# A change to a kernel

A Trainium2 kernel in raw Bass. Each change is traced through the code before it is run; then its result is given, and at the end why.

## The inputs

From the reference program:

~~~python
kernel_name = 'mk_conv_preact_d4_conv_nchw384_r2_9b6290'
~~~

The reference program's inputs, by name, type and shape:

~~~text
x: float32 [16, 192, 32, 32]
L0_conv_w_large: float32 [192, 1, 13, 13]
L0_conv_w_small: float32 [192, 1, 3, 3]
L0_conv_g_l: float32 [192]
L0_conv_b_l: float32 [192]
L0_conv_m_l: float32 [192]
L0_conv_v_l: float32 [192]
L0_conv_g_s: float32 [192]
L0_conv_b_s: float32 [192]
L0_conv_m_s: float32 [192]
L0_conv_v_s: float32 [192]
L0_conv_g_i: float32 [192]
L0_conv_b_i: float32 [192]
L0_conv_m_i: float32 [192]
L0_conv_v_i: float32 [192]
L1_conv_w_qkv: float32 [576, 192]
L1_conv_b_qkv: float32 [576]
L1_conv_w_proj: float32 [192, 192]
L1_conv_b_proj: float32 [192]
L1_conv_bias_table: float32 [49, 6]
L2_conv_W_proj: float32 [416, 192]
L2_conv_b_proj: float32 [416]
L2_conv_A_log: float32 [192, 16]
L2_conv_D: float32 [192]
L2_conv_dt_bias: float32 [192]
L2_conv_W_out: float32 [192, 192]
L2_conv_b_out: float32 [192]
L3_conv_W_proj: float32 [416, 192]
L3_conv_b_proj: float32 [416]
L3_conv_A_log: float32 [192, 16]
L3_conv_D: float32 [192]
L3_conv_dt_bias: float32 [192]
L3_conv_W_out: float32 [192, 192]
L3_conv_b_out: float32 [192]
~~~

## The kernel

This version passes the check below. Parts that the changes do not touch are left out, as marked.

~~~python
import numpy as np
from contextlib import ExitStack
import concourse.bass as bass
from concourse import mybir
F32 = mybir.dt.float32
BF16 = mybir.dt.bfloat16
ALU = mybir.AluOpType
ACT = mybir.ActivationFunctionType
AX = mybir.AxisListType
TAPS, STRIP, STRIPS, IMAGES = 13, 4, 8, 16
ROWS_PER_WINDOW, WINDOWS = 4, 4
J = 16
STEP, QUAD, QUADS = 12, 4, 3
GROUP_CH = 6
# ... lines 15 to 20 stand in the diff
        self.first = isinstance(it, int) and it == 0 and s == 0
    def count(self, per_step, more):
        return self.it * (2 * per_step) + (self.s * per_step + more)
    def channel(self, more):
        return self.it * (2 * STEP) + (self.s * STEP + more)
def conv_layer(nc, tag, x_src, x_dst, w, consts):
    ctx = ExitStack()
    with ctx:
        sb = lambda name, shape, dt=F32: ctx.enter_context(nc.sbuf_tensor(f"{tag}_{name}", shape, dt))
        ps = lambda name, shape: ctx.enter_context(nc.psum_tensor(f"{tag}_{name}", shape, F32))
        sem = lambda name: ctx.enter_context(nc.semaphore(f"{tag}_{name}"))
        PIX = STRIP * 32
        TAP_ROWS = ROWS_PER_WINDOW * TAPS
        COLS = (STRIPS + 3) * IMAGES
        KERNEL = 192 * J
        x = sb("x", [128, 192, PIX])
        toeplitz = [sb(f"toeplitz{i}", [128, STEP, 32, J]) for i in range(2)]
        xn = sb("xn", [128, 2, STEP, PIX])
        strips_t = [sb(f"strips_t{i}", [128, QUAD, COLS]) for i in range(2)]
        w_hi_mid = sb("w_hi_mid", [KT, 192, J], BF16)
        w_low = sb("w_low", [KT, 192, J], BF16)
        select = sb("select", [KT, 32, 128], BF16)
        shift_all = sb("shift_all", [128, 192])
        ident = sb("ident", [128, 128])
        strip_avg = sb("strip_avg", [128, 128])
        stats = sb("stats", [128, 4, 2, 6])
        moments = sb("moments", [128, 4, 2])
        g_mom = sb("g_mom", [128, 4, 2])
        var_eps = sb("var_eps", [128, 4])
        rstd = sb("rstd", [128, 4])
        shift = sb("shift", [128, 4])
# ... lines 52 to 69 stand in the diff
        norm_step, averaged, rstd_made, xn_made = sem("norm_step"), sem("averaged"), sem("rstd_made"), sem("xn_made")
        shifted = sem("shifted")
        stats_seen = sem("stats_seen")
        transposed, strips_made = sem("transposed"), sem("strips_made")
        t_filled, t_drained = sem("t_filled"), sem("t_drained")
        conv_done, added = sem("conv_done"), sem("added")
        PAIRS_OF_STEPS = STEPS // 2
        src = x_src.rearrange("b c h w -> b c (h w)")
        dst = x_dst.rearrange("b c h w -> b c (h w)")
        N_CONSTS = 13
        def schedule(eng, step):
            for s in range(2):
                step(Step(0, s))
            with eng.Fori(1, PAIRS_OF_STEPS - 1) as it:
                for s in range(2):
# ... lines 85 to 90 stand in the diff
            return not is_step(k, STEPS - 1)
        def has_next_pair(k):
            return not (isinstance(k.it, int) and k.it == PAIRS_OF_STEPS - 1)
        def channels(k, first, n):
            c0 = k.channel(first)
            return slice(c0, c0 + n) if isinstance(c0, int) else bass.ds(c0, n)
# ... lines 97 to 108 stand in the diff
                def load(first_pair):
                    for strip in range(STRIPS):
                        c0 = first_pair * (2 * STEP)
                        sl = slice(c0, c0 + 2 * STEP) if isinstance(c0, int) else bass.ds(c0, 2 * STEP)
                        sp.dma_start(x[IMAGES * strip:IMAGES * (strip + 1), sl, :],
                                     src[:, sl, PIX * strip:PIX * (strip + 1)]).then_inc(x_loaded, 16)
                def store(pair):
                    sp.wait_ge(added, pair * (2 * QUADS) + 2 * QUADS)
                    c0 = pair * (2 * STEP)
                    sl = slice(c0, c0 + 2 * STEP) if isinstance(c0, int) else bass.ds(c0, 2 * STEP)
                    for strip in range(STRIPS):
                        sp.dma_start(dst[:, sl, PIX * strip:PIX * (strip + 1)],
                                     x[IMAGES * strip:IMAGES * (strip + 1), sl, :]).then_inc(stored, 16)
                sp.wait_ge(power_made, 2)
# ... lines 123 to 130 stand in the diff
                    store(pair)
                sp.wait_ge(stored, 16 * STRIPS * PAIRS_OF_STEPS)
            @block.tensor
            def _(pe):
                def average(pair):
                    pe.wait_ge(norm_step, pair * 8 + 4)
                    nc.tensor.matmul(out_ps[:, 1, 0:8], strip_avg[:, :], moments[:].rearrange("p a b -> p (a b)"),
                                     start=True, stop=True).then_inc(averaged, 1)
                def transposes(k, q):
                    half, quad = (k.s, q) if q < QUADS else (1 - k.s, 0)
                    slot = (QUADS * k.s + q) % 2
                    if quad == 0:
                        pe.wait_ge(xn_made, k.count(1, 1 if q == 0 else 2))
                    if not (isinstance(k.it, int) and k.it == 0 and QUADS * k.s + q < 2):
                        pe.wait_ge(strips_made, k.count(QUADS, q - 1))
                    for i in range(QUAD):
                        last = nc.tensor.transpose(tr_ps[:, slot, PIX * i:PIX * (i + 1)],
                                                   xn[:, half, QUAD * quad + i, :], ident[:, :])
                    last.then_inc(transposed, 1)
                def build(k, fills):
                    for i in fills:
                        unit = i % 2
                        if k is None:
                            if i >= 2:
                                pe.wait_ge(t_drained, i - 1)
                            cs = slice(0, STEP)
                        else:
                            pe.wait_ge(t_drained, k.count(T_FILLS, T_FILLS + i - 1))
                            cs = channels(k, STEP, STEP)
                        for xi in range(X_PER_FILL):
                            for part, t in enumerate((w_hi_mid, w_low)):
                                last = nc.tensor.matmul(t_ps[:, unit, xi, 0:192],
                                                        select[:, X_PER_FILL * i + xi, :], t[:, cs, :],
                                                        start=(part == 0), stop=(part == 1))
                        last.then_inc(t_filled, 1)
                def convolve(k, q):
                    slot = (QUADS * k.s + q) % 2
                    if q == 0:
                        pe.wait_ge(t_drained, k.count(T_FILLS, T_FILLS))
                    pe.wait_ge(strips_made, k.count(QUADS, q + 1))
                    if not (isinstance(k.it, int) and k.it == 0 and QUADS * k.s + q < 2):
                        pe.wait_ge(added, k.count(QUADS, q - 1))
                    for i in range(QUAD):
                        for o in range(WINDOWS):
                            first = 4 * (WINDOWS - 1 - o)
                            last = nc.tensor.matmul(out_ps[:, slot, PIX * i:PIX * (i + 1)],
                                                    strips_t[slot][:, i, IMAGES * o:IMAGES * o + 128],
                                                    toeplitz[k.s][:, QUAD * q + i, :, first:first + 4],
                                                    start=(o == 0), stop=(o == WINDOWS - 1))
# ... lines 180 to 185 stand in the diff
                            build(k, range(3 * q, min(3 * q + 3, T_FILLS)))
                        if k.s == 0 and q == 1 and has_next_pair(k):
                            if not k.first:
                                pe.wait_ge(added, k.count(QUADS, 0))
                            average(k.it + 1)
                            pe.wait_ge(norm_step, k.it * 8 + 13)
                        convolve(k, q)
                pe.wait_ge(consts_loaded, 16 * N_CONSTS)
                average(0)
                pe.wait_ge(weights_made, 1)
                build(None, range(T_FILLS))
                transposes(Step(0, 0), 0)
                schedule(pe, step)
            @block.scalar
            def _(act):
                def evacuate(k, i):
                    buf = 0 if k is None else 1 - k.s
                    act.wait_ge(t_filled, i + 1 if k is None else k.count(T_FILLS, T_FILLS + i + 1))
                    if k is not None and i == 0 and not k.first:
                        act.wait_ge(conv_done, k.count(QUADS, 0))
                    nc.scalar.activation(
                        toeplitz[buf][:, :, X_PER_FILL * i:X_PER_FILL * (i + 1), :].rearrange("p c x j -> p x c j"),
                        t_ps[:, i % 2, :, 0:192].rearrange("p x (c j) -> p x c j", j=J),
# ... lines 209 to 216 left out
            @block.vector
            def _(dve):
                def norm_stats(pair, cs):
                    dve.wait_ge(x_loaded, pair * (16 * STRIPS) + 16 * STRIPS)
                    for g in range(4):
                        for half in range(2):
                            last = nc.vector.bn_stats(stats[:, g, half, :],
                                                      x[:, cs(GROUP_CH * g + 3 * half, 3), :].rearrange("p c x -> p (c x)"))
                    last.then_inc(norm_step, 1)
                    dve.wait_ge(norm_step, pair * 8 + 1)
                    dve.sem_inc(stats_seen, 1)
                    for g in range(4):
                        last = nc.vector.bn_aggr(moments[:, g, :], stats[:, g, :, :].rearrange("p a b -> p (a b)"))
                    last.then_inc(norm_step, 1)
                    dve.wait_ge(norm_step, pair * 8 + 2)
                    nc.vector.tensor_tensor(g_mom[:, :, 0], moments[:, :, 0], moments[:, :, 0], ALU.mult).then_inc(norm_step, 1)
                    dve.wait_ge(norm_step, pair * 8 + 3)
                    nc.vector.tensor_tensor(moments[:, :, 1], moments[:, :, 1], g_mom[:, :, 0], ALU.add).then_inc(norm_step, 1)
                def norm_finish(pair):
                    dve.wait_ge(averaged, pair + 1)
                    nc.vector.tensor_copy(g_mom[:].rearrange("p a b -> p (a b)"), out_ps[:, 1, 0:8]).then_inc(norm_step, 1)
                    dve.wait_ge(norm_step, pair * 8 + 5)
                    nc.vector.tensor_tensor(var_eps[:, :], g_mom[:, :, 0], g_mom[:, :, 0], ALU.mult).then_inc(norm_step, 1)
                    dve.wait_ge(norm_step, pair * 8 + 6)
                    nc.vector.scalar_tensor_tensor(var_eps[:, :], g_mom[:, :, 1], 1e-5, var_eps[:, :],
                                                   ALU.add, ALU.subtract).then_inc(norm_step, 1)
                    dve.wait_ge(rstd_made, pair + 1)
                    nc.vector.scalar_tensor_tensor(shift[:, :], g_mom[:, :, 0], -1.0, rstd[:, :],
                                                   ALU.mult, ALU.mult).then_inc(norm_step, 1)
                    dve.wait_ge(norm_step, pair * 8 + 8)
                def normalise(pair, half, cs):
                    for g in range(2):
                        gg = 2 * half + g
                        last = nc.vector.tensor_scalar(
                            xn[:, half, GROUP_CH * g:GROUP_CH * (g + 1), :].rearrange("p c x -> p (c x)"),
                            x[:, cs(GROUP_CH * gg, GROUP_CH), :].rearrange("p c x -> p (c x)"),
                            rstd[:, gg:gg + 1], shift[:, gg:gg + 1], ALU.mult, ALU.add)
                    last.then_inc(xn_made, 1)
                def strips(k, q):
                    slot = (QUADS * k.s + q) % 2
                    dve.wait_ge(transposed, k.count(QUADS, q + 1))
                    if not (isinstance(k.it, int) and k.it == 0 and QUADS * k.s + q < 2):
                        dve.wait_ge(conv_done, k.count(QUADS, q - 1))
                    t = tr_ps[:, slot, :].rearrange("p (c m) -> p c m", c=QUAD)
                    nc.vector.tensor_copy(strips_t[slot][0:64, :, 2 * IMAGES:2 * IMAGES + 128], t[64:128, :, :])
                    nc.vector.tensor_copy(strips_t[slot][64:128, :, IMAGES:IMAGES + 128], t[0:64, :, :]).then_inc(strips_made, 1)
                def add(k, q):
                    slot = (QUADS * k.s + q) % 2
                    dve.wait_ge(conv_done, k.count(QUADS, q + 1))
# ... lines 266 to 268 left out
                    nc.vector.tensor_tensor(view, out_ps[:, slot, :].rearrange("p (c x y) -> p c y x", c=QUAD, y=STRIP),
                                            view, ALU.add).then_inc(added, 1)
                def in_pair(k, pairs_on):
                    c0 = k.it * (2 * STEP) + 2 * STEP * pairs_on
                    return lambda a, n: slice(c0 + a, c0 + a + n) if isinstance(c0, int) else bass.ds(c0 + a, n)
                def step(k):
                    nxt = in_pair(k, 1)
                    for q in range(QUADS):
                        if q + 1 < QUADS or has_next(k):
                            strips(k, q + 1)
                        if not (k.first and q == 0):
                            add(k, q - 1)
                        if not has_next_pair(k):
                            continue
                        if k.s == 0 and q == 0:
                            norm_stats(k.it + 1, nxt)
                        if k.s == 0 and q == 1:
                            norm_finish(k.it + 1)
                        if k.s == 1 and q == 0:
# ... lines 288 to 340 stand in the diff
                strips(Step(0, 0), 0)
                schedule(dve, step)
                add(Step(PAIRS_OF_STEPS - 1, 1), 2)
            @block.gpsimd
            def _(pool):
                def power(pair):
                    pool.wait_ge(norm_step, pair * 8 + 7)
# ... lines 348 to 359 stand in the diff
                nc.gpsimd.tensor_tensor(variances[:, :], variances[:, :], minus_half[0:96, :], ALU.pow).then_inc(power_made, 1)
                power(0)
                schedule(pool, step)
class Batch:
    def __init__(self, it, s):
        self.it, self.s = it, s
        self.first = isinstance(it, int) and it == 0 and s == 0
    def count(self, per_batch, more):
        return self.it * (2 * per_batch) + (self.s * per_batch + more)
CHUNK = 96
S_STEPS, S_RING, U_RING = 12, 4, 3
S_WINDOWS = 2 * S_STEPS
# ... lines 372 to 386 left out
FIRST_FILLS = ["norm", "de.0", "de.1", "de.2", "bc", "bt", "x.0", "x.1", "dx.0", "x.2", "dx.1", "dx.2"]
MAIN_FILLS = flat(fill_order(False, False))
EARLY = len(MAIN_FILLS) - len(flat(fill_order(True, False)))
class Fill:
    def __init__(self, it, per_pair, offset):
        self.number = it * per_pair + offset
# ... lines 393 to 397 left out
def ssm_layers(nc, x_src, x_dst, w2, w3, consts, images):
# ... lines 399 to 402 left out
    with ctx:
        sb = lambda name, shape, dt=F32: ctx.enter_context(nc.sbuf_tensor(f"{tag}_{name}", shape, dt))
        ps = lambda name, shape: ctx.enter_context(nc.psum_tensor(f"{tag}_{name}", shape, F32))
        sem = lambda name: ctx.enter_context(nc.semaphore(f"{tag}_{name}"))
        C, L, HALF = CHUNK, 1024, 512
# ... lines 408 to 410 left out
        xn = sb("xn", [C + 1, 2, 2, HALF])
# ... lines 412 to 453 left out
        x_loaded = sem("x_loaded")
# ... lines 455 to 497 left out
        def fill(n, name):
# ... lines 499 to 502 left out
            offset = len(FIRST_FILLS) - (0 if host.first else EARLY) + host.s * per
            return Fill(host.it, 2 * per, offset + flat(slots(host)).index(name))
        def ring(kind, i):
            return USES.index((kind, i)) % U_RING
        def await_place(eng, n, kind, i):
            use = USES.index((kind, i)) - U_RING
            if use < 0:
                if not n.first:
                    eng.wait_ge(scanned, n.count(SCANS, 2 * use + 2))
            elif USES[use][0] == "u":
                eng.wait_ge(scanned, n.count(SCANS, 2 * USES[use][1] + 2))
            elif n.first:
                eng.wait_ge(scanned, n.count(SCANS, 2 * USES[use - U_RING][1] + 2))
            else:
                eng.wait_ge(out_taken, before(n).count(3, USES[use][1] + 1))
# ... lines 518 to 520 left out
        def await_fill(eng, f):
            eng.wait_ge(filled, f.number + 1)
        def await_drained(eng, f):
            eng.wait_ge(drained, f.number + 1)
        def schedule(eng, prologue, early, late, tail):
# ... lines 526 to 532 left out
            for layer in range(2):
# ... lines 534 to 538 left out
                if last > first:
                    with eng.Fori(first, last) as it:
# ... lines 541 to 555 left out
        with nc.Block() as block:
            @block.sync
            def _(sp):
                def load(n):
                    sp.dma_start(x[:, :, :], image(sources, n).rearrange("(c p) h w -> p c (h w)", p=C)).then_inc(x_loaded, 16)
# ... lines 561 to 574 left out
                def load_c(n, q):
                    if not n.first:
                        sp.wait_ge(c_applied, n.count(S_STEPS, q - 3))
                    for par in range(2):
                        rows = c_dram[n.s].rearrange("(q i a) t -> q a i t", i=2, a=2)[q, par]
                        sp.dma_start(c_rep[64 * par:64 * par + 64, 2 * q:2 * q + 2, :],
                                     rows[None, :, :].to_broadcast([64, 2, L])).then_inc(c_loaded[q], 16)
                def load_delta(n, db):
                    sp.wait_ge(delta_made, n.count(3, db + 1))
                    if db == 2 and not n.first:
                        sp.sem_inc(delta_seen, 1)
                        sp.wait_ge(decay_made, n.count(TILES_S, 0))
                        sp.sem_inc(rep_free, 1)
# ... lines 588 to 591 left out
                def prologue(n):
                    load(n)
# ... lines 594 to 601 left out
                    sp.dma_start(xn[C:C + 1, :, :, :], consts["ones"]).then_inc(consts_loaded, 16)
                    sp.wait_ge(xn_made, 1)
                    load(after(n))
# ... lines 605 to 618 left out
                def late(n):
# ... lines 620 to 622 left out
                    if not is_last(n) and not is_last(m):
                        sp.wait_ge(xn_made, m.count(1, 1))
                        load(after(m))
# ... lines 626 to 628 left out
                    if not is_last(n):
# ... lines 630 to 632 left out
                        sp.sem_inc(c_store_seen, 1)
                        load_c(m, 0)
                        sp.wait_ge(decay_made, n.count(TILES_S, 16))
                        sp.sem_inc(rep_free, 1)
# ... lines 637 to 642 left out
            @block.tensor
            def _(pe):
                def fill_u(n, w):
# ... lines 646 to 651 left out
                    if not (n.first and w < U_RING):
                        await_place(pe, n, "u", w)
                        pe.sem_inc(window_free, 1)
                    for c in range(8):
                        k, g = divmod(c, 2)
                        for r in (2 * win, 2 * win + 1):
                            rows = slice(32 * r, 32 * r + 32)
                            for par in range(2):
                                at = 256 * g + 64 * k
                                made = nc.tensor.matmul(u_ps[64 * par:64 * par + 64, ring("u", w), r - 2 * win, at:at + 64],
                                                        dx_t[rows, n.s, db, k, 64 * g:64 * g + 64],
                                                        b_diag[rows, npq, c, par, :], start=True, stop=True)
                                if c == 7:
                                    made.then_inc(u_filled, 1)
# ... lines 666 to 682 left out
                def project(n, wt, db):
                    pe.wait_ge(xn_made, n.count(1, 1))
                    for ci in range(2):
                        for g in range(2):
                            last = nc.tensor.matmul(scratch[64 * g:64 * g + 64, :], wt[n.layer][:, ci, 64 * db:64 * db + 64],
                                                    xn[:, ci, g, :], start=(ci == 0), stop=(ci == 1))
                    last.then_inc(filled, 1)
                def project_bc(n):
                    pe.wait_ge(xn_made, n.count(1, 1))
                    for ci in range(2):
                        for i in range(4):
                            which, g = divmod(i, 2)
                            last = nc.tensor.matmul(scratch[32 * i:32 * i + 32, :], w_bc[n.layer][:, ci, 32 * which:32 * which + 32],
                                                    xn[:, ci, g, :], start=(ci == 0), stop=(ci == 1))
                    last.then_inc(filled, 1)
                def turn_b(n):
                    pe.wait_ge(bc_kept, n.count(1, 1))
                    pe.sem_inc(rows_seen, 1)
# ... lines 701 to 709 left out
                def project_out(host, n, q):
# ... lines 711 to 716 left out
                    pe.sem_inc(window_free, 1)
                    for db in range(3):
                        for g in range(2):
                            for e in range(2):
                                rows = slice(64 * g, 64 * g + 64)
# ... lines 722 to 775 left out
            @block.scalar
            def _(act):
                def exps(n, s):
# ... lines 779 to 781 left out
                    for npi in range(2):
# ... lines 783 to 785 left out
                        nc.scalar.activation(decay[:, 2 * (s % 2) + npi, :], delta_rep[:, db, :], ACT.Exp,
                                             scale=a_neg[:, n.layer, col:col + 1]).then_inc(decay_made, 1)
# ... lines 788 to 790 left out
                def take_norm(n):
# ... lines 792 to 794 left out
                    nc.scalar.activation(g_neg_mean[:, :], scratch[0:C, 0:2], ACT.Copy, scale=-1.0).then_inc(norm_step, 1)
# ... lines 796 to 801 left out
                    for ci in range(2):
                        last = nc.scalar.activation(var_eps[:, ci:ci + 1], g_mean_sq[:, ci:ci + 1], ACT.Identity,
                                                    scale=-1.0, bias=g_sq_eps[:, ci:ci + 1])
                    last.then_inc(norm_step, 1)
                def normalise(n):
                    act.wait_ge(shift_made, n.count(1, 1))
                    for ci in range(2):
                        for g in range(2):
                            last = nc.scalar.activation(by_lane(xn[0:C, ci, g, :]), of_half(x[:, ci, :], g), ACT.Identity,
                                                        scale=rstd[:, ci:ci + 1], bias=shift[:, ci:ci + 1])
                    last.then_inc(xn_made, 1)
                def take_delta(n, db):
# ... lines 814 to 821 left out
                    nc.scalar.activation(delta[:, db, :], delta[:, db, :], ACT.Exp, scale=-1.0).then_inc(soft_step, 1)
# ... lines 823 to 834 left out
                def take_x(n, db):
                    f = fill(n, f"x.{db}")
                    await_fill(act, f)
                    nc.scalar.activation(in_order(y_sb[:, n.s, db, :]), by_lane(scratch[:, :]), ACT.Copy,
                                         scale=d_skip[n.layer][:, db:db + 1])
# ... lines 840 to 915 left out
            @block.vector
            def _(dve):
                def scan(n, s, win, npi):
# ... lines 919 to 927 left out
                    t = slice(win * HALF, (win + 1) * HALF)
                    u = u_ps[:, ring("u", 2 * s + win), :, :].rearrange("p r (t n) -> p n (r t)", n=2)[:, npi]
                    start = 0.0 if win == 0 else h[:, s % S_RING, npi, HALF - 1:HALF]
                    nc.vector.tensor_tensor_scan(h[:, s % S_RING, npi, t], decay[:, 2 * (s % 2) + npi, t], u, start,
                                                 ALU.mult, ALU.add).then_inc(scanned, 1)
                def channel_stats(n, ci):
                    if ci == 0:
                        dve.wait_ge(x_loaded, n.count(16, 16))
# ... lines 936 to 938 left out
                def channel_moments(n):
                    dve.wait_ge(stats_made, n.count(4, 4))
                    dve.sem_inc(stats_seen, 1)
# ... lines 942 to 944 left out
                def diagonals(n, npq):
# ... lines 946 to 948 left out
                    b = b[:, :, None, :].to_broadcast([128, 16, 32, 2])
                    m = lane[:, :].rearrange("p (j i) -> p j i", i=2)[:, None, :, :].to_broadcast([128, 16, 32, 2])
                    nc.vector.tensor_tensor(b_diag[:, npq].rearrange("p c a (j i) -> p (c a) j i", i=2), b, m,
                                            ALU.mult).then_inc(diag_made, 1)
                def keep_y(n, db):
                    dve.wait_ge(y_summed, n.count(S_STEPS, 4 * db + 4))
                    nc.vector.tensor_tensor(y_sb[:, n.s, db, :], y_ps[:, :], y_sb[:, n.s, db, :], ALU.add).then_inc(y_kept, 1)
                def prologue(n):
# ... lines 957 to 963 left out
                    nc.vector.tensor_scalar(a_neg[:, :, :], a_neg[:, :, :], -1.0, None, ALU.mult).then_inc(consts_made, 1)
# ... lines 965 to 990 left out
            @block.gpsimd
            def _(pool):
                def apply_c(n, s):
# ... lines 994 to 998 left out
                    nc.gpsimd.tensor_tensor(view, view, c_rep[:, 2 * q:2 * q + 2, :], ALU.mult).then_inc(c_applied, 1)
                def power(n):
# ... lines 1001 to 1003 left out
                    nc.gpsimd.tensor_tensor(shift[:, :], g_neg_mean[:, :], rstd[:, :], ALU.mult).then_inc(shift_made, 1)
                def finish_delta(n, db):
                    pool.wait_ge(soft_step, n.count(6, 2 * db + 2))
                    nc.gpsimd.tensor_tensor(delta[:, db, :], relu[:, :], delta[:, db, :], ALU.add).then_inc(delta_made, 1)
                def make_dx(n, db):
# ... lines 1009 to 1016 left out
                    nc.gpsimd.tensor_tensor(view(dx[:, :]), view(x_kept[:, :]), d, ALU.mult).then_inc(dx_made, 1)
                def add_residual(n, q):
# ... lines 1019 to 1021 left out
                    nc.gpsimd.tensor_tensor(x_res[:, q, :], x_res[:, q, :], o_sb[:, q, :], ALU.add).then_inc(res_added, 1)
# ... lines 1023 to 1059 left out
MASK_ROWS = slice(64, 112)
A_FILLS = 59
DEN_AT = (3, 2, 1)
def quadrant(i):
    return slice(HEAD * i, HEAD * (i + 1))
def halo(tile):
# ... lines 1066 to 1068 left out
    return r0, r1, (r1 - r0) * TILE_W, (r1 - r0) * (TILE_W + PAD), (slice(0, PAD) if tx == 0 else slice(TILE_W - PAD, TILE_W))
def tile_at(tile):
    ty, tx = tile
    first = 512 * tx + 128 * ty
    return slice(first, first + 128)
def attention(nc, tag, x_src, x_dst, w, consts, batches):
    L, HALF = 1024, 512
    ctx = ExitStack()
    with ctx:
        sb = lambda name, shape, dt=F32: ctx.enter_context(nc.sbuf_tensor(f"{tag}_{name}", shape, dt))
        ps = lambda name, shape: ctx.enter_context(nc.psum_tensor(f"{tag}_{name}", shape, F32))
        sem = lambda name: ctx.enter_context(nc.semaphore(f"{tag}_{name}"))
        x = sb("x", [CHUNK, 2, L])
        x_res = sb("x_res", [CHUNK, 2, L])
        xn = sb("xn", [CHUNK, 2, L])
# ... lines 1084 to 1133 left out
        x_loaded, res_loaded, out_stored = sem("x_loaded"), sem("res_loaded"), sem("out_stored")
# ... lines 1135 to 1152 left out
        class Use:
            def __init__(self, n, offset):
                self.unit = (A_FILLS * n.s + offset) % 2
                self.number = n.it * (2 * A_FILLS) + (A_FILLS * n.s + offset)
                self.before = n.it * A_FILLS + (A_FILLS * n.s + offset) // 2
# ... lines 1158 to 1178 left out
        def await_all(eng, waits):
            for semaphore, value in waits:
                eng.wait_ge(semaphore, value)
                eng.sem_inc(wait_passed, 1)
        def await_fill(eng, f):
            eng.wait_ge(filled, f.number + 1)
        def await_drained(eng, f):
            eng.wait_ge(drained[f.unit], f.before + 1)
# ... lines 1187 to 1190 left out
        def schedule(eng, prologue, main, tail):
# ... lines 1192 to 1194 left out
            if last_pair > 1:
                with eng.Fori(1, last_pair) as it:
# ... lines 1197 to 1205 left out
        src = x_src.rearrange("b (c p) h w -> b p c (h w)", p=CHUNK)
# ... lines 1207 to 1211 left out
        with nc.Block() as block:
            @block.sync
            def _(sp):
                sp.dma_start(x[:, :, :], src[0]).then_inc(x_loaded, 16)
# ... lines 1216 to 1223 left out
                def load(n):
                    sp.dma_start(x[:, :, :], src[n.count(1, 0)]).then_inc(x_loaded, 16)
                def load_residual(n):
                    sp.dma_start(x_res[:, :, :], src[n.count(1, 0)]).then_inc(res_loaded, 16)
                def move_parts(n):
                    m = after(n)
                    q, k = 0, 1
                    for part, (t, made, k_made, places) in enumerate((
# ... lines 1232 to 1236 left out
                        sp.wait_ge(made, m.count(k_made, k_made))
# ... lines 1238 to 1241 left out
                        for base, out, side in places:
                            for first_row, h0, h1 in ((0 + 128 * side, 0, 4), (256 + 64 * side, 4, 6)):
                                rows = qk_dram[part, first_row:first_row + (h1 - h0) * HEAD, :].rearrange("(h d) t -> d h t", d=HEAD)
                                sp.dma_start(out[m.s][base:base + 32, h0:h1, :], rows).then_inc(part_loaded[part], 16)
# ... lines 1246 to 1260 left out
                def prologue():
                    load_residual(ZERO)
                    sp.wait_ge(xn_made, 1)
                    load(Batch(0, 1))
                    move_parts(None)
                    move_rows(None)
                def main(n):
                    if has(n, 2):
                        sp.wait_ge(xn_made, n.count(1, 2))
                        load(Batch(n.it + 1, n.s))
# ... lines 1271 to 1278 left out
            @block.tensor
            def _(pe):
# ... lines 1281 to 1287 left out
                def project(n):
                    m = after(n)
                    pe.wait_ge(xn_made, m.count(1, 1))
                    for j in range(3):
                        f = project_use(n, j)
                        await_unit(pe, f)
                        for half in range(2):
                            for c in range(2):
                                last = nc.tensor.matmul(work[:, f.unit, half, :], w_qk[:, c, 128 * j:128 * (j + 1)],
                                                        xn[:, c, half * HALF:(half + 1) * HALF],
                                                        start=(c == 0), stop=(c == 1))
                        last.then_inc(filled, 1)
                    for j in range(4):
                        f = project_use(n, 3 + j)
                        await_unit(pe, f)
                        for i in range(2):
                            for c in range(2):
                                last = nc.tensor.matmul(work[:, f.unit, i, 0:192], xn[:, c, tile_at(TILES[2 * j + i])], w_v[:, c, :],
# ... lines 1306 to 1347 left out
                def pass_b(n, g):
# ... lines 1349 to 1353 left out
                    for half in range(2):
                        t = slice(half * HALF, (half + 1) * HALF)
# ... lines 1356 to 1411 left out
            @block.scalar
            def _(act):
                def normalise(m):
# ... lines 1415 to 1418 left out
                    for c in range(2):
                        last = nc.scalar.activation(image(xn[:, c, :]), x[:, c, :].rearrange("p (y s x) -> p s y x", s=2, x=TILE_W), ACT.Identity,
                                                    scale=rstd[:, c:c + 1], bias=shift[:, c:c + 1])
                    last.then_inc(xn_made, 1)
                def take_qk(n):
# ... lines 1424 to 1428 left out
                    for j in range(3):
# ... lines 1430 to 1432 left out
                        nc.scalar.activation(qk1[:, j, :], whole, ACT.Identity, scale=qk_scale[:, j:j + 1],
                                             bias=qk_bias[:, j:j + 1]).then_inc(high_made, 1)
                        nc.scalar.activation(qk[:, j, :], whole, ACT.Identity, scale=qk_scale[:, j:j + 1],
# ... lines 1436 to 1439 left out
                def exps(n, g, i):
# ... lines 1441 to 1449 left out
                    act.sem_inc(drained[f.unit], 1)
# ... lines 1451 to 1463 left out
                def take_rows(n):
# ... lines 1465 to 1470 left out
                    act.sem_inc(drained[f.unit], 1)
# ... lines 1472 to 1497 left out
            @block.vector
            def _(dve):
                def norm_stats(m):
                    k = m.count(7, 0)
                    dve.wait_ge(x_loaded, m.count(16, 16))
                    for i in range(4):
                        c, half = divmod(i, 2)
                        last = nc.vector.bn_stats(stats[:, i, :], x[:, c, half * HALF:(half + 1) * HALF])
                    last.then_inc(norm_step, 1)
                    dve.wait_ge(norm_step, k + 1)
                    dve.sem_inc(stats_seen, 1)
                    for c in range(2):
                        last = nc.vector.bn_aggr(moments[:, c, :], stats[:, 2 * c:2 * c + 2, :].rearrange("p a b -> p (a b)"))
                    last.then_inc(norm_step, 1)
                    dve.wait_ge(norm_step, k + 2)
                    for c in range(2):
                        last = nc.vector.scalar_tensor_tensor(moments[:, c, 1:2], moments[:, c, 0:1],
                                                              moments[:, c, 0:1], moments[:, c, 1:2], ALU.mult, ALU.add)
                    last.then_inc(norm_step, 1)
                def norm_finish(f, m):
# ... lines 1518 to 1522 left out
                    for c in range(2):
                        last = nc.vector.scalar_tensor_tensor(var_eps[:, c:c + 1], g_mom[:, c, 0:1], g_mom[:, c, 0:1],
                                                              g_mom[:, c, 1:2], ALU.mult, ALU.subtract)
                    last.then_inc(norm_step, 1)
                    dve.wait_ge(norm_step, k + 4)
                    nc.vector.tensor_scalar(var_eps[:, :], var_eps[:, :], -1.0, 1e-5, ALU.mult, ALU.add).then_inc(norm_step, 1)
                    dve.wait_ge(rstd_made, m.count(1, 1))
                    nc.vector.scalar_tensor_tensor(shift[:, :], g_mom[:, :, 0], -1.0, rstd[:, :],
                                                   ALU.mult, ALU.mult).then_inc(norm_step, 2)
                def take_v(n):
# ... lines 1533 to 1535 left out
                    for j in range(4):
                        f = project_use(n, 3 + j)
                        await_fill(dve, f)
                        nc.vector.tensor_tensor(v[m.s][:, 2 * j:2 * j + 2, :], work[:, f.unit, :, 0:192],
                                                b_v[:, None, :].to_broadcast([128, 2, 192]), ALU.add).then_inc(drained[f.unit], 1)
# ... lines 1541 to 1548 left out
                def maxima(n):
# ... lines 1550 to 1569 left out
                    nc.vector.tensor_scalar(m_hi[:], m_max[:], -1.0, None, ALU.mult).then_inc(max_step, 1)
# ... lines 1571 to 1576 left out
                    nc.vector.tensor_tensor(pad_arg[:], pad_arg[:], m_lo[:], ALU.add).then_inc(max_step, 1)
# ... lines 1578 to 1583 left out
                def split_padding(n):
# ... lines 1585 to 1589 left out
                    nc.vector.tensor_tensor(pad_exp[:], pad_exp[:], pad_hi[:], ALU.subtract).then_inc(small_step, 1)
# ... lines 1591 to 1594 left out
                    nc.vector.tensor_tensor(rows4(4), by_group(pad_exp), by_group(pad_hi), ALU.subtract).then_inc(max_step, 2)
                def divide(n, g):
# ... lines 1597 to 1599 left out
                    nc.vector.tensor_tensor(att[:, g, :], att[:, g, :], den[:, :], ALU.mult).then_inc(att_made, 1)
# ... lines 1601 to 1616 left out
                def prologue():
                    norm_stats(ZERO)
                    dve.wait_ge(consts_loaded, 16 * N_CONSTS)
                    nc.vector.tensor_tensor(qk_bias[:, :], qk_bias[:, :], qk_scale[:, :], ALU.mult).then_inc(consts_made, 1)
# ... lines 1621 to 1658 left out
            def _(pool):
                def split(n):
                    m = after(n)
                    for j in range(3):
                        await_drained(pool, project_use(n, j))
                        nc.gpsimd.tensor_tensor(qk[:, j, :], qk[:, j, :], qk1[:, j, :], ALU.subtract).then_inc(rest_made, 1)
# ... lines 1665 to 1667 left out
                    for j in range(3):
                        nc.gpsimd.tensor_tensor(qk3[:, j, :], qk[:, j, :], qk2[:, j, :], ALU.subtract).then_inc(low_made, 1)
# ... lines 1670 to 1683 left out
def shape_constants():
# ... lines 1685 to 1717 left out
    centre = (dx[:, None] == 6) & (5 + np.arange(6)[None, :] == 6 + r[:, None])
    out["centre"] = np.repeat(centre.astype(np.float32), 192, 1)
    rule = np.zeros((116, 4, 63), np.float32)
    for base in (0, 64):
# ... lines 1722 to 1795 left out
~~~

## The check

Each version is built for the chip and then run in the instruction-level simulator with its race detector on. The run must end, and the outputs must be finite and agree with the reference within bounds. A version can fail by a data race, a semaphore race, a deadlock, NaN or inf, wrong values, a read of memory that it has not written, or a refusal by the build. The simulator fills memory that was never written with NaN and refuses most reads of bytes that still belong to an earlier tile. The race detector takes semaphore waits and drains, with what follows from them, as order. Queue order serves between TensorE's matmuls and transposes, except in the row-tile case below; on another engine it does not order a compute instruction's write after an earlier compute instruction's read, whatever the distance. It also counts as data races, when nothing orders them, two engines on one PSUM bank and 32-partition quadrant, reads included; two matmuls from different row tiles of one tiling mode into one bank and quadrant; and two Pool instructions in which different Q7 cores both read or both write the same 16 partitions, the cores being counted from each operand's start partition. A wait on an engine's compute instruction covers its earlier compute instructions. Most reads of SBUF or PSUM bytes last written under another tensor's name are refused, padding included.

## Change 1, to the kernel above

~~~diff
--- before.py
+++ after.py
@@ -15,6 +15,8 @@
 STEPS = 192 // STEP
 T_FILLS, X_PER_FILL = 8, 4
 KT = 116
+ROOM = 96
+WEIGHT_BLOCKS = [slice(0, 48), slice(48, 120), slice(120, 192)]
 class Step:
     def __init__(self, it, s):
         self.it, self.s = it, s
@@ -52,18 +54,21 @@
         minus_half = sb("minus_half", [128, 6])
         variances = sb("variances", [96, 6])
         factors_dram = nc.dram_tensor(f"{tag}_factors", [1, 3 * 192], F32).ap()
-        room0 = toeplitz[1][:].rearrange("p c x j -> p (c x j)")
-        room1 = xn[:].rearrange("p a c x -> p (a c x)")
+        room0 = x[:, ROOM + 48:192, :].rearrange("p c x -> p (c x)")
+        room1 = x[:, ROOM + 24:ROOM + 48, :].rearrange("p c x -> p (c x)")
+        room2 = x[:, ROOM:ROOM + 24, :].rearrange("p c x -> p (c x)")
         w_large = room0[0:TAP_ROWS, 0:KERNEL]
         scales = room0[:, KERNEL:KERNEL + 12 * 192]
         w_small = room1[0:TAP_ROWS, 0:6 * 192]
         centre = room1[0:TAP_ROWS, 6 * 192:2 * 6 * 192]
         toeplitz_rule = room1[0:KT, 2304:2304 + 4 * 63]
-        high_f32 = room1[0:TAP_ROWS, 0:KERNEL]
+        high_f32 = room2[0:TAP_ROWS, 0:KERNEL]
         t_ps = ps("t_ps", [128, 2, X_PER_FILL, 256])
         tr_ps = ps("tr_ps", [128, 2, 512])
         out_ps = ps("out_ps", [128, 2, 512])
         consts_loaded, weights_step, power_made = sem("consts_loaded"), sem("weights_step"), sem("power_made")
+        pool_weights_step, pool_weights_made = sem("pool_weights_step"), sem("pool_weights_made")
+        zeroed, scaled, shift_step = sem("zeroed"), sem("scaled"), sem("shift_step")
         variances_loaded = sem("variances_loaded")
         factors_stored, factors_loaded = sem("factors_stored"), sem("factors_loaded")
         weights_made, x_loaded, stored = sem("weights_made"), sem("x_loaded"), sem("stored")
@@ -85,6 +90,34 @@
                     step(Step(it, s))
             for s in range(2):
                 step(Step(PAIRS_OF_STEPS - 1, s))
+        kinds = scales.rearrange("p (k b c) -> p k b c", k=4, b=3)
+        g_scale, mean, offset, factor = (kinds[:, i] for i in range(4))
+        def weight_block(ops, eng, block, steps, made):
+            cs = WEIGHT_BLOCKS[block]
+            n = cs.stop - cs.start
+            by_j = lambda t, js: t.rearrange("p (j c) -> p j c", j=js)[:, :, cs]
+            scale = lambda branch, js: g_scale[0:TAP_ROWS, branch, None, cs].to_broadcast([TAP_ROWS, js, n])
+            full = w_large.rearrange("p (j c) -> p c j", j=J)[:, cs]
+            rest = high_f32.rearrange("p (c j) -> p c j", j=J)[:, cs]
+            some = by_j(w_large, J)[:, 5:11]
+            small_sum = by_j(w_small, 6)
+            base = 0 if block < 2 else 6
+            ops.tensor_tensor(small_sum, small_sum, scale(1, 6), ALU.mult)
+            ops.tensor_tensor(by_j(centre, 6), by_j(centre, 6), scale(2, 6), ALU.mult)
+            ops.tensor_tensor(by_j(w_large, J), by_j(w_large, J), scale(0, J), ALU.mult).then_inc(steps, 1)
+            eng.wait_ge(steps, base + 1)
+            ops.tensor_tensor(small_sum, small_sum, by_j(centre, 6), ALU.add).then_inc(steps, 1)
+            eng.wait_ge(steps, base + 2)
+            ops.tensor_tensor(some, some, small_sum, ALU.add).then_inc(steps, 1)
+            eng.wait_ge(steps, base + 3)
+            ops.tensor_copy(w_hi_mid[0:TAP_ROWS, cs], full).then_inc(steps, 1)
+            eng.wait_ge(steps, base + 4)
+            ops.tensor_tensor(rest, full, w_hi_mid[0:TAP_ROWS, cs], ALU.subtract).then_inc(steps, 1)
+            eng.wait_ge(steps, base + 5)
+            ops.tensor_copy(w_hi_mid[64:64 + TAP_ROWS, cs], rest)
+            ops.tensor_copy(w_low[0:TAP_ROWS, cs], rest).then_inc(steps, 1)
+            eng.wait_ge(steps, base + 6)
+            ops.tensor_tensor(w_low[0:TAP_ROWS, cs], rest, w_low[0:TAP_ROWS, cs], ALU.subtract).then_inc(made, 1)
         def is_step(k, number):
             return isinstance(k.it, int) and 2 * k.it + k.s == number
         def has_next(k):
@@ -97,12 +130,15 @@
         with nc.Block() as block:
             @block.sync
             def _(sp):
+                sp.dma_start(variances[:, :], w["variances"]).then_inc(variances_loaded, 16)
+                for strip in range(STRIPS):
+                    sp.dma_start(x[IMAGES * strip:IMAGES * (strip + 1), 0:2 * STEP, :],
+                                 src[:, 0:2 * STEP, PIX * strip:PIX * (strip + 1)]).then_inc(x_loaded, 16)
                 for r in range(ROWS_PER_WINDOW):
                     sp.dma_start(w_large[TAPS * r:TAPS * (r + 1), :].rearrange("p (j c) -> p j c", j=J),
                                  w["large"][3 - r:3 - r + J].rearrange("j x c -> x j c")).then_inc(consts_loaded, 16)
                     sp.dma_start(w_small[TAPS * r:TAPS * (r + 1), :].rearrange("p (j c) -> p j c", j=6),
                                  w["small"][8 - r:8 - r + 6].rearrange("j x c -> x j c")).then_inc(consts_loaded, 16)
-                sp.dma_start(variances[:, :], w["variances"]).then_inc(variances_loaded, 16)
                 for t, a in ((scales[:, 0:9 * 192], w["scales"]), (centre, consts["centre"]), (toeplitz_rule, consts["toeplitz_rule"]),
                              (ident[:], consts["ident"]), (strip_avg[:], consts["strip_avg"])):
                     sp.dma_start(t, a).then_inc(consts_loaded, 16)
@@ -123,8 +159,13 @@
                 sp.dma_start(factors_dram[0, :].rearrange("(p k) -> p k", k=6), variances[:, :]).then_inc(factors_stored, 16)
                 sp.wait_ge(factors_stored, 16)
                 sp.dma_start(scales[:, 9 * 192:12 * 192], factors_dram[:, :].to_broadcast([128, 3 * 192])).then_inc(factors_loaded, 16)
-                load(0)
-                with sp.Fori(1, PAIRS_OF_STEPS) as pair:
+                first_of_room = ROOM // (2 * STEP)
+                with sp.Fori(1, first_of_room) as pair:
+                    sp.wait_ge(x_loaded, pair * (16 * STRIPS))
+                    load(pair)
+                sp.wait_ge(weights_made, 1)
+                sp.wait_ge(pool_weights_made, 2)
+                with sp.Fori(first_of_room, PAIRS_OF_STEPS) as pair:
                     sp.wait_ge(x_loaded, pair * (16 * STRIPS))
                     load(pair)
                 with sp.Fori(0, PAIRS_OF_STEPS) as pair:
@@ -180,6 +221,8 @@
                     last.then_inc(conv_done, 1)
                 def step(k):
                     for q in range(QUADS):
+                        if is_step(k, 1) and q == QUADS - 1:
+                            pe.wait_ge(pool_weights_made, 2)
                         if q + 1 < QUADS or has_next(k):
                             transposes(k, q + 1)
                         if has_next(k):
@@ -288,53 +331,32 @@
                             normalise(k.it + 1, 0, nxt)
                         if k.s == 1 and q == 2:
                             normalise(k.it + 1, 1, nxt)
+                cs0 = lambda a, n: slice(a, a + n)
                 def prepare():
-                    kinds = scales.rearrange("p (k b c) -> p k b c", k=4, b=3)
-                    g, m, b, factor = (kinds[:, i] for i in range(4))
                     nc.vector.memset(minus_half[:, :], -0.5)
                     nc.vector.memset(w_hi_mid[:, :, :], 0.0)
-                    nc.vector.memset(w_low[:, :, :], 0.0)
+                    nc.vector.memset(w_low[:, :, :], 0.0).then_inc(zeroed, 1)
                     for t in strips_t:
                         nc.vector.memset(t[:, :, :], 0.0)
                     dve.wait_ge(variances_loaded, 16)
                     nc.vector.tensor_scalar(variances[:, :], variances[:, :], 1e-5, None, ALU.add).then_inc(power_made, 1)
+                    norm_stats(0, cs0)
                     dve.wait_ge(consts_loaded, 16 * N_CONSTS)
                     for xo in range(32):
                         nc.vector.tensor_copy(select[:, xo, :].rearrange("p (r x) -> p r x", r=4),
                                               toeplitz_rule.rearrange("p (r u) -> p r u", r=4)[:, :, 31 - xo:63 - xo])
                     dve.wait_ge(factors_loaded, 16)
-                    nc.vector.tensor_tensor(g, g, factor, ALU.mult).then_inc(weights_step, 1)
-                    dve.wait_ge(weights_step, 1)
-                    scale = lambda branch, js: g[0:TAP_ROWS, branch, None, :].to_broadcast([TAP_ROWS, js, 192])
-                    by_j = lambda t, js: t.rearrange("p (j c) -> p j c", j=js)
-                    nc.vector.tensor_tensor(m, m, g, ALU.mult)
-                    nc.vector.tensor_tensor(by_j(w_small, 6), by_j(w_small, 6), scale(1, 6), ALU.mult)
-                    nc.vector.tensor_tensor(by_j(centre, 6), by_j(centre, 6), scale(2, 6), ALU.mult)
-                    nc.vector.tensor_tensor(by_j(w_large, J), by_j(w_large, J), scale(0, J), ALU.mult).then_inc(weights_step, 1)
-                    dve.wait_ge(weights_step, 2)
-                    nc.vector.tensor_tensor(b, b, m, ALU.subtract)
-                    nc.vector.tensor_tensor(w_small, w_small, centre, ALU.add).then_inc(weights_step, 1)
-                    dve.wait_ge(weights_step, 3)
-                    nc.vector.tensor_tensor(shift_all[:, :], b[:, 0, :], b[:, 1, :], ALU.add)
-                    some = w_large[:, 5 * 192:11 * 192]
-                    nc.vector.tensor_tensor(some, some, w_small, ALU.add).then_inc(weights_step, 1)
-                    dve.wait_ge(weights_step, 4)
-                    nc.vector.tensor_tensor(shift_all[:, :], shift_all[:, :], b[:, 2, :], ALU.add)
-                    full = w_large.rearrange("p (j c) -> p c j", j=J)
-                    rest = high_f32.rearrange("p (c j) -> p c j", j=J)
-                    nc.vector.tensor_copy(w_hi_mid[0:TAP_ROWS], full).then_inc(weights_step, 1)
-                    dve.wait_ge(weights_step, 5)
-                    nc.vector.tensor_tensor(rest, full, w_hi_mid[0:TAP_ROWS], ALU.subtract).then_inc(weights_step, 1)
-                    dve.wait_ge(weights_step, 6)
-                    nc.vector.tensor_copy(w_hi_mid[64:64 + TAP_ROWS], rest)
-                    nc.vector.tensor_copy(w_low[0:TAP_ROWS], rest).then_inc(weights_step, 1)
-                    dve.wait_ge(weights_step, 7)
-                    nc.vector.tensor_tensor(w_low[0:TAP_ROWS], rest, w_low[0:TAP_ROWS], ALU.subtract).then_inc(weights_step, 1)
-                    dve.wait_ge(weights_step, 8)
-                    dve.sem_inc(weights_made, 1)
+                    nc.vector.tensor_tensor(g_scale, g_scale, factor, ALU.mult).then_inc(scaled, 1)
+                    dve.wait_ge(scaled, 1)
+                    nc.vector.tensor_tensor(mean, mean, g_scale, ALU.mult).then_inc(shift_step, 1)
+                    dve.wait_ge(shift_step, 1)
+                    nc.vector.tensor_tensor(offset, offset, mean, ALU.subtract).then_inc(shift_step, 1)
+                    dve.wait_ge(shift_step, 2)
+                    nc.vector.tensor_tensor(shift_all[:, :], offset[:, 0, :], offset[:, 1, :], ALU.add).then_inc(shift_step, 1)
+                    dve.wait_ge(shift_step, 3)
+                    nc.vector.tensor_tensor(shift_all[:, :], shift_all[:, :], offset[:, 2, :], ALU.add).then_inc(shift_step, 1)
+                    weight_block(nc.vector, dve, 0, weights_step, weights_made)
                 prepare()
-                cs0 = lambda a, n: slice(a, a + n)
-                norm_stats(0, cs0)
                 norm_finish(0)
                 normalise(0, 0, cs0)
                 normalise(0, 1, cs0)
@@ -348,12 +370,19 @@
                     nc.gpsimd.tensor_tensor(rstd[:, :], var_eps[:, :], minus_half[:, 0:4], ALU.pow).then_inc(rstd_made, 1)
                 def add_shift(k):
                     pool.wait_ge(xn_made, k.count(1, 1))
+                    if k.first:
+                        pool.wait_ge(shift_step, 4)
                     cs = channels(k, 0, STEP)
                     view = x[:, cs, :]
                     nc.gpsimd.tensor_tensor(view, view, shift_all[:, cs, None].to_broadcast([128, STEP, PIX]),
                                             ALU.add).then_inc(shifted, 1)
                 def step(k):
                     add_shift(k)
+                    if is_step(k, 0) or is_step(k, 1):
+                        if k.s == 0:
+                            pool.wait_ge(zeroed, 1)
+                            pool.wait_ge(scaled, 1)
+                        weight_block(nc.gpsimd, pool, 1 + k.s, pool_weights_step, pool_weights_made)
                     if k.s == 0 and has_next_pair(k):
                         power(k.it + 1)
                 pool.wait_ge(power_made, 1)
~~~

### Trace

1. Inventory, in diff order.
 - Constants: `ROOM = 96` and `WEIGHT_BLOCKS` 0:48, 48:120, 120:192.
 - Rooms: `room0/1/2` become slices of `x` instead of `toeplitz[1]` and `xn`; `high_f32` moves to `room2`.
 - Five new semaphores: `pool_weights_step`, `pool_weights_made`, `zeroed`, `scaled`, `shift_step`.
 - `weight_block` prepares one block of `w_hi_mid` and `w_low` on a chosen engine.
 - SP: `variances` and pair 0 load first; pairs 1..3 load, then two waits, then pairs 4..7.
 - PE: one wait on `pool_weights_made` in step 1, q = 2.
 - DVE: `norm_stats(0)` moves into `prepare`; DVE does the shift chain and block 0 only.
 - Pool: `shift_step` wait in the first `add_shift`; blocks 1 and 2 in steps 0 and 1.

2. Room sizes. `x` is [128, 192, 128]. `room0` has 48*128 = 6144 elements, and `w_large` 3072 plus `scales` 2304 is 5376. `room1` has 3072, against 2304 + 252 = 2556. `room2` has 3072, exactly `KERNEL`. The three cover channels 144:192, 120:144 and 96:120. All accesses go under the name `x`, so no bytes change name. `toeplitz` and `xn` lose their aliases: `xn` is written by `normalise` before `transposes`, and each evacuation writes `X_PER_FILL` rows of all channels, 8*4 = 32 over eight fills. SBUF does not grow.

3. Who writes each room before its first read? `N_CONSTS` is 13: eight DMAs in the r loop and five in the tuple loop. `variances` has its own semaphore. DVE waits for `16 * N_CONSTS` before `select`, and for `factors_loaded` before `g_scale`. The DMA of `scales[:, 0:9*192]` covers kinds 0..2 and the factors DMA covers kind 3. Every element is written.

4. Do x loads overwrite rooms in use? `first_of_room` = 96 // 24 = 4. Pairs 1, 2, 3 write channels 24:96, below the rooms. Pair 4 starts at 96, behind `sp.wait_ge(weights_made, 1)` and `sp.wait_ge(pool_weights_made, 2)`. The DVE room readers (`select` copies, shift chain, block 0) precede the increment of `weights_made`, and a wait on a compute instruction covers earlier compute instructions of that engine. The Pool readers precede the second `pool_weights_made`. The constant DMAs are covered through DVE's waits. No WAR remains.

5. `x_loaded` values. Pair 0 gives 8*16 = 128. The first loop waits 128, 256, 384 before pairs 1, 2, 3, and the second waits 512 before pair 4, up to 896 before pair 7. Increments of different pairs cannot mix, so DVE's waits for 128 and 256 are each met by one set only.

6. `weight_block` counts. The six stages raise `steps` to 1 (large scale), 2 (small + centre), 3 (`some`), 4 (hi copy), 5 (rest), 6 (two copies); the seventh raises `made`. Block 0 waits 1..6 on `weights_step`. Block 1 waits 1..6 on `pool_weights_step`; block 2 has base 6 and waits 7..12. Each in-place or dependent access has a wait before it. The two copies at stage 6 write different bytes and only read `rest`, and the final subtract waits for both.

7. Shapes. `by_j(w_small, 6)` is [52, 6, n], and `scale(1, 6)` is broadcast to the same. `some` is rows 5:11 of sixteen, [52, 6, n]. `full` is [52, n, 16], and so are `rest` and `w_hi_mid[0:52, cs]`. For block 1 n = 72, for block 2 n = 72, for block 0 n = 48; together 192. Every channel is scaled once, in its own block, and `g_scale` itself is multiplied only once, on DVE.

8. Is the same code legal on Pool? All operands lie in SBUF and none in PSUM. Patterns have a partition dim and two free dims. The Trainium skill's GPSIMD page lists `tensor_copy`, and describes TENSOR_TENSOR in an ordinary fp32 path; it does not speak of mixed fp32 and bf16 inputs. No printed rule refuses it, so some doubt about the build stays.

9. Q7 cores. `w_hi_mid[64:64 + TAP_ROWS, cs]` starts at partition 64, so cores 0..3 write 64..115, where `add_shift` uses cores 4..7. Can the two be unordered? The Trainium skill's GPSIMD page warns that consecutive Pool instructions are no barrier. Before the shifted copy, Pool waited on `steps` base+5, which covers `add_shift`. After it, the wait for base+6 covers the copy. Its only unordered neighbour, the `w_low` copy, reads `rest` from partition 0 with the same cores and writes 0..51, disjoint from 64..115. That closes it.

10. Pool against DVE. The memsets of `w_hi_mid` and `w_low` end at `zeroed`, on which Pool waits. `add_shift` of step 0 waits `xn_made` 1, which DVE increments after block 0, so block 0 is complete before block 1 begins. Block 1's unwaited last subtract meets `power(1)` (`rstd`) and `add_shift` on channels 12:24, then block 2 on other columns. None overlaps.

11. PE reads. `build(None)` takes channels 0:12 after `weights_made`. Step 0 builds 12:24, step 1 24:36, step 2 36:48, step 3 48:60. The new wait sits in step 1, so it precedes 48:60, and it covers block 2, first used by step 9 at 120:132. Rows 52..63 are zero from memsets covered by `weights_made`.

12. Can the new waits form a cycle? Pool's second `pool_weights_made` needs `power(1)`, thus `norm_step` 15. DVE reaches it in step 0, q = 1, needing pair 1 (loaded before SP's waits), `averaged` 2 and `conv_done` 1. PE gives both in step 0: its `average(1)` needs `norm_step` 12, from DVE's q = 0, and its next wait is 13, made by the copy in `norm_finish`. Pool block 1 before `power(1)` needs `zeroed` and `scaled`, and through the `add_shift` before it `xn_made` 1 and `shift_step` 4. `add_shift` of step 1 needs `xn_made` 2, from the prologue. Nothing needs PE past its wait in step 1, q = 2, nor pairs 4..7. The lines of `add` at 266..268 are not shown; a wait there on `shifted` for the step would be met by `add_shift`, which precedes each block. No cycle.

13. Removed waits on DVE. The old wait for `weights_step` 8 is gone; block 0's last subtract writes `w_low`, which later DVE code does not touch. The shift chain waits `scaled` 1 and `shift_step` 1, 2, 3, and Pool waits 4. The block 0 write over the memset is ordered by the wait on `scaled`, a later DVE instruction.

14. `norm_stats(0)` moved. It waits `x_loaded` 128 and raises `norm_step` to 4; PE's `average(0)` waits for 4 and for all constants. `norm_finish(0)` waits `averaged` 1, Pool's `power(0)` waits 7. `shift` and `rstd` ordering is unchanged.

15. Weighing. No certain fault was found and none possible on a schedule. The riskiest new access is the load of pairs 4..7 over the rooms, closed by `sp.wait_ge(pool_weights_made, 2)` beside `weights_made`. What is left is a small doubt over mixed dtypes on Pool and over the unseen lines. A pass is forecast.

Verdict before the run: it passes the check (chance of passing: 86 in 100).

### Result

The version passed the check.

## Why change 1 passed

A near version deadlocked:

~~~text
DeadlockException: Deadlock detected!
simulate(): machine quiescent with 5 timeline(s) still parked — deadlock:
  The program has branches, so an instruction said to be still to come may never run.
  Core 0: PE is stuck at I-957 (EventSemaphore, just before kernel.py:188): l0_pool_weights_made (Sem104) is 0 and must be >= 2. Nothing found on this core adds to it.
  Core 0: SP is stuck at I-181 (RegisterMove): l0_pool_weights_made (Sem104) is 0 and must be >= 2. Nothing found on this core adds to it.
[cut]
~~~

From that version to this one:

~~~diff
--- before.py
+++ after.py
@@ -221,7 +221,7 @@
                     last.then_inc(conv_done, 1)
                 def step(k):
-                    if k.s == 1 and not is_step(k, 1):
-                        pe.wait_ge(pool_weights_made, 2)
                     for q in range(QUADS):
+                        if is_step(k, 1) and q == QUADS - 1:
+                            pe.wait_ge(pool_weights_made, 2)
                         if q + 1 < QUADS or has_next(k):
                             transposes(k, q + 1)
@@ -379,4 +379,9 @@
                 def step(k):
                     add_shift(k)
+                    if is_step(k, 0) or is_step(k, 1):
+                        if k.s == 0:
+                            pool.wait_ge(zeroed, 1)
+                            pool.wait_ge(scaled, 1)
+                        weight_block(nc.gpsimd, pool, 1 + k.s, pool_weights_step, pool_weights_made)
                     if k.s == 0 and has_next_pair(k):
                         power(k.it + 1)
~~~

Most easily broken is the handover of the last two weight blocks. SP holds pairs 4..7, whose loads overwrite the rooms, behind `sp.wait_ge(pool_weights_made, 2)`, and PE waits for the same 2 before it reads channels 48:60. That semaphore is raised only by `weight_block(nc.gpsimd, pool, 1 + k.s, pool_weights_step, pool_weights_made)`, once in step 0 and once in step 1.

The near version lacks that call. Its message says of both PE and SP that `l0_pool_weights_made` "is 0 and must be >= 2" and "Nothing found on this core adds to it". The call with its `zeroed` and `scaled` waits is what cures this. The PE wait also moved, from `if k.s == 1 and not is_step(k, 1)` to step 1, q = 2; either place precedes step 3's build of 48:60, and without the call nothing raises `pool_weights_made`, so the move alone would cure nothing (not run).

The rule comes from code and message: a wait needs increments that can reach its value. Here they do. Block 1 needs `zeroed` and `scaled`, and through the `add_shift` before it `xn_made` 1 and `shift_step` 4; block 2 comes after `power(1)`, which needs `norm_step` 15, and `xn_made` 2. PE supplies `averaged` 2 and `conv_done` 1 in step 0, before its own wait.

The trace in hindsight. The forecast was right. Step 12 decided it, with step 6 for the increment of `made` and step 4 for the rooms. Recounted: 13 constant DMAs; blocks of 48, 72 and 72 make 192 channels; Pool waits 1..6, then 7..12; `x_loaded` 512 before pair 4; `norm_step` 15 for `power(1)`; step 3 builds 48:60. Step 12 rested partly on the left-out lines of `add`, and said so. The pass settles step 8's doubt about mixed fp32 and bf16 operands on Pool for this build and simulator; a run on the chip was not made.

To carry over. When part of a preparation moves to another engine behind a new semaphore, find the calls that raise it, count them against each waiter's value, and check that they need nothing issued after those waits.
